# A change to a kernel

A Trainium2 kernel in raw Bass. Each change is traced through the code before it is run; then its result is given, and at the end why.

## The inputs

The reference program's inputs, by name, type and shape:

~~~text
x: float32 [6250, 16]
src: int32 [200000]
dst: int32 [200000]
edge_attr_16: float32 [200000, 16]
edge_weight: float32 [200000]
L2_gnn_W_msg: float32 [16, 256]
L2_gnn_b_msg: float32 [256]
L2_gnn_W_attn: float32 [16, 256]
L2_gnn_b_attn: float32 [256]
L3_gnn_W1: float32 [16, 32]
L3_gnn_b1: float32 [32]
L3_gnn_W2: float32 [32, 64]
L3_gnn_b2: float32 [64]
L3_gnn_W3: float32 [64, 128]
L3_gnn_b3: float32 [128]
L3_gnn_Wl1: float32 [128, 64]
L3_gnn_bl1: float32 [64]
L3_gnn_Wl2: float32 [64, 32]
L3_gnn_bl2: float32 [32]
L3_gnn_Wl3: float32 [32, 16]
L3_gnn_bl3: float32 [16]
~~~

## The kernel

This version passes the check below. Parts that the changes do not touch are left out, as marked.

~~~python
from contextlib import ExitStack
import concourse.bass as bass
from concourse import mybir
P = 128
# ... lines 5 to 10 stand in the diff
SLOTS = 8
EPS = 1e-5
BIG = 2e38
PAD_SCORE = -1e30
class SelfOrder:
    def __init__(self, eng, sem, base=0):
        self.eng, self.sem, self.n, self.i, self.per = eng, sem, base, None, 0
    def enter(self, i, per):
        self.i, self.per, self.start = i, per, self.n
# ... lines 20 to 27 left out
def hold(eng, sem, value):
    eng.wait_ge(sem, value)
    eng.nop(nofuse=True)
def bc(ap, axis, n):
    ap = ap.unsqueeze(axis)
    shape = list(ap.shape)
    shape[axis] = n
    return ap.broadcast_to(shape)
def gnn_program(nc, x, src, dst, edge_attr, edge_weight, W_msg, b_msg, W_attn, b_attn,
                W1, b1, W2, b2, W3, b3, Wl1, bl1, Wl2, bl2, Wl3, bl3, out):
    N, F = x.shape
    E = src.shape[0]
    A = -(-N // P)
    NP = A * P
# ... lines 42 to 44 left out
    U = 3
    TILES = -(-(OCTETS + NP) // P)
# ... lines 47 to 49 left out
    C = F * F
    AH = NP // 8
    EP = 125
# ... lines 53 to 58 stand in the diff
    ONES0 = len(ATTR_PARTS) * F
    PAD0 = ONES0 + 3
    KX = PAD0 + 1
    REC = 3 * C
    assert E % SLOTS == 0 and E % EP == 0 and EC % (2 * HG) == 0 and EC % (2 * CH) == 0 and F == 16 and C == 256
    dram = lambda name, shape, dt=F32: nc.dram_tensor(name, shape, dt).ap()
    info_d = dram("node_info", (NP, 4))
    h1_d, h2_d = dram("h1", (NP, F)), dram("h2", (NP, F))
    first_h_d = dram("first_edges_h", (E + NP, F))
# ... lines 68 to 73 stand in the diff
    by_part = lambda v: v.rearrange("(p c) -> p c", p=EP)
    nodes = lambda d: d.rearrange("(a b) f -> b a f", b=P)
    top = ExitStack()
    with top:
        n_names = [0]
        def alloc(ctx):
            def sb(name, shape, dt=F32):
                n_names[0] += 1
                return ctx.enter_context(nc.sbuf_tensor(f"{name}_{n_names[0]}", shape, dt))
            def ps(name, shape, dt=F32):
                n_names[0] += 1
                return ctx.enter_context(nc.psum_tensor(f"{name}_{n_names[0]}", shape, dt))
            return sb, ps
        def sem(name):
            return top.enter_context(nc.semaphore(name))
        sb, _ = alloc(top)
        iota = sb("iota", [P, AH])
        part = sb("part", [P, 1])
        ident = sb("ident", [P, P])
        ident_h = sb("ident_h", [P, P], BF16)
        before = sb("before", [P, P])
# ... lines 95 to 102 left out
        src_e = sb("src_e", [P, EC + 2 * CH], I32)
# ... lines 104 to 113 left out
        dinv = sb("dinv", [P, A])
        dinv_node = sb("dinv_node", [P, A])
# ... lines 116 to 122 stand in the diff
        n_landed = [0] * RING
        def mend_index(order, to, n_first, part, length, spare, some, alone):
# ... lines 125 to 131 left out
        def carry_over(order, last, whole, carry, width, n, bufs, sems, turn):
            tail, whole_t, carry_t, shifted, psT, psN, psC = bufs
# ... lines 134 to 144 left out
        def carry_over_pe(pe, last, whole, width, n, bufs, sems, turn):
            tail, whole_t, carry_t, shifted, psT, psN, psC = bufs
            s_end, s_endT, s_car, s_carT = sems
            pe.wait_ge(s_end, turn + 1)
            nc.tensor.transpose(psT[0:width, 0:n], last[0:n, :], ident[0:n, 0:n])
            nc.tensor.transpose(psN[0:width, 0:n], whole[0:n, 0:1].broadcast_to([n, width]),
                                ident[0:n, 0:n]).then_inc(s_endT, 1)
            pe.wait_ge(s_car, turn + 1)
            nc.tensor.transpose(psC[0:n, 0:width], shifted[:, 0:n], ident[0:width, 0:width]).then_inc(s_carT, 1)
        def edge_sums(name, width, table):
# ... lines 155 to 160 stand in the diff
                vals = sb("vals", [P, 2, ch, width])
                sums = sb("sums", [P, 2, ch, width])
                idx = sb("idx", [P, 2, CH], I32)
# ... lines 164 to 182 stand in the diff
                    if table is not None:
# ... lines 184 to 190 stand in the diff
                    for k in range(2):
                        pool.wait_ge(s_w[k], w0 + 16 * (nch // 2 + 1))
                    pool.wait_ge(s_blanked, turn * 16 + 16)
                    nc.gpsimd.indirect_dma_start(mended[0:EP, :], None, R,
                                                 bass.IndirectOffsetOnAxis(mend_e[0:EP, 0:1], 0)).then_inc(s_old, 16)
                    pool.wait_ge(s_new, turn + 1)
                    nc.gpsimd.indirect_dma_start(R, bass.IndirectOffsetOnAxis(mend_e[0:EP, 0:1], 0),
                                                 mended[0:EP, :], None).then_inc(s_mended, 16)
                    pool.wait_ge(s_mended, turn * 16 + 16)
                @block.sync
                def _(sp):
                    sp.wait_ge(s_blank, turn + 1)
# ... lines 203 to 208 stand in the diff
                                sp.dma_start(vals[0:EP, k, :, :],
# ... lines 210 to 217 stand in the diff
                    nc.vector.memset(blank[:, :], 0.0).then_inc(s_blank, 1)
                    order(nc.vector.memset(last[:, :], 0.0))
                    for k in range(2):
# ... lines 221 to 230 stand in the diff
                                for f8 in range(8):
                                    f = bass.ds(g * 8 + f8, 1)
# ... lines 233 to 237 left out
                            if table is not None:
                                nc.vector.tensor_copy(idx[0:EP, k, :],
                                                      src_e[0:EP, bass.ds(n * CH + 2 * CH, CH)]).then_inc(s_free, 1)
                            order(nc.vector.memset(tick[:, :], 0.0))
                            nc.vector.tensor_copy(last[0:EP, :], sums[0:EP, k, ch - 1, :]).then_inc(s_sum, 1)
                            hold(dve, s_sum, n + (sum0 + 1))
                        order.leave(nch // 2)
                    carry_over(order, last, whole_e, carry, width, EP, bufs, sems, turn)
                    dve.wait_ge(s_old, turn * 16 + 16)
                    nc.vector.tensor_tensor(mended[0:EP, :], mended[0:EP, :], carry[0:EP, :], ALU.add).then_inc(s_new, 1)
# ... lines 248 to 253 stand in the diff
            with ctx:
                sb, _ = alloc(ctx)
# ... lines 256 to 258 left out
                iters = A // RING
# ... lines 260 to 263 left out
                def _(pool):
                    with pool.Fori(0, iters) as i:
                        for j in range(RING):
                            hold(pool, idx_ready, i * RING + (base + j + 1))
                            nc.gpsimd.indirect_dma_start(
                                ring[:, j, :], None, table,
                                bass.IndirectOffsetOnAxis(idx[:, j:j + 1], 0)).then_inc(landed[j], 16)
# ... lines 271 to 291 left out
        ctx = ExitStack()
# ... lines 293 to 326 left out
            def _(pool):
                nc.gpsimd.iota(iota_i[:, :], [[1, AH]], 0, 0)
                nc.gpsimd.iota(part_i[:, :], [[0, 1]], 0, 1)
                nc.gpsimd.iota(nid_i[:, :], [[P, A]], 0, 1).then_inc(s_iota, 1)
# ... lines 331 to 404 left out
                hot_t = sb("hot_t", [P, 2, TILES])
                p_of = sb("p_of", [P, A])
                t_of = sb("t_of", [P, A])
                tab = sb("tab", [P, A, 4])
# ... lines 409 to 424 left out
                def _(pool):
                    nc.gpsimd.iota(p245_i[:, :], [[TILES, P + 1]], 0, 0).then_inc(s_i, 1)
# ... lines 427 to 500 left out
                def _(sp):
                    sp.wait_ge(s_tab, 1)
                    sp.dma_start(nodes(info_d), tab[:, :, :]).then_inc(s_tabw, 16)
                    sp.wait_ge(s_tabw, 16)
# ... lines 505 to 532 left out
                def _(pool):
                    nc.gpsimd.iota(rid_i[:, :], [[1, TILES]], 0, TILES).then_inc(s_r, 1)
                    run(pool)
# ... lines 536 to 567 left out
                def _(pool):
                    run(pool)
# ... lines 570 to 591 left out
        def normalise(order, act_sem, act_done, act_n, sbufs, table):
            mean, var, sq = sbufs
# ... lines 594 to 601 left out
            nc.vector.engine_nop().then_inc(act_sem, 1)
            dve.wait_ge(act_done, act_n)
            nc.vector.reciprocal(dinv[:, :], var[:, 1, :])
            order(nc.vector.reciprocal(mean[:, :], var[:, 0, :]))
# ... lines 606 to 641 stand in the diff
            (cnt,) = more
            order(nc.vector.tensor_scalar(cnt[:, :], deg[:, :], 1.0, None, ALU.max))
# ... lines 644 to 650 stand in the diff
            by_src = ps("by_src", [P, 2, 512])
            halves = ((0, 512), (512, AH - 512))
            GC = 8
# ... lines 654 to 657 left out
            with ctx:
# ... lines 659 to 669 left out
                def _(sp):
                    sp.wait_ge(s_zero, 1)
                    flat = first_h_d[0:E, :].rearrange("(p g c) f -> p g (c f)", p=EP, g=8)
                    for g in range(8):
                        sp.dma_start(flat[:, g, :], zeros[0:EP, :]).then_inc(s_clear, 16)
# ... lines 675 to 689 left out
                def _(dve):
# ... lines 691 to 702 left out
                    with dve.Fori(0, A // RING - 1) as i:
                        for j in range(RING):
# ... lines 705 to 707 left out
                            nc.vector.tensor_copy(rows[:, j:j + 1, :], table[:, a, :]).then_inc(s_put, 1)
                    steps["dve"] = order.n
            ctx = ExitStack()
            with ctx:
                sb, _ = alloc(ctx)
# ... lines 713 to 719 stand in the diff
                hd = sb("hd", [P, CH, F])
                num, den = sb("num", [P, CH, F]), sb("den", [P, CH, F])
# ... lines 722 to 727 left out
                s_lhs, s_hot, s_mm = sem("msgs_ready"), sem("hot_src_ready"), sem("scattered")
                s_z, s_wt = sem("zeros_ready"), sem("weight_in")
                s_hs, s_fh = [sem(f"src_h_in{k}") for k in range(2)], [sem(f"first_h_in{k}") for k in range(2)]
                s_free, s_fill = sem("src_h_used"), sem("dst_h_filled")
                block = ctx.enter_context(nc.Block())
                @block.gpsimd
                def _(pool):
                    with pool.Fori(0, NCH // 2) as i:
                        for k in range(2):
                            hold(pool, s_free, i * 2 + (k + 1))
                            for c in range(CH):
                                nc.gpsimd.indirect_dma_start(
                                    hs[0:EP, k, c, :], None, h1_d,
                                    bass.IndirectOffsetOnAxis(idx[0:EP, k, c:c + 1], 0)).then_inc(s_hs[k], 16)
                @block.sync
                def _(sp):
                    sp.dma_start(weight[0:EP, :], by_part(edge_weight)).then_inc(s_wt, 16)
                    rows = first_h_d[0:E, :].rearrange("(p c) f -> p c f", p=EP)
                    with sp.Fori(0, NCH // 2) as i:
                        for k in range(2):
                            n = i * 2 + k
                            hold(sp, s_fill, n + 1)
                            sp.dma_start(first_h[0:EP, k, :, :], rows[:, bass.ds(n * CH, CH), :]).then_inc(s_fh[k], 16)
# ... lines 751 to 810 left out
                def _(pe):
# ... lines 812 to 815 left out
                    with pe.Fori(0, NCH // 2) as i:
                        for kg in range(2 * GROUPS):
                            hold(pe, s_lhs, i * (2 * GROUPS) + (kg + 1))
                            for c in range(GC):
# ... lines 820 to 825 left out
                                last.then_inc(s_mm, 1)
                    for h, (h0, hn) in enumerate(halves):
                        nc.tensor.matmul(by_src[:, h, 0:hn], zero[:, 0:P], zero[:, 0:hn], start=False, stop=True,
                                         skip_group_check=True)
# ... lines 830 to 836 stand in the diff
                s_fl, s_tr, s_tc, s_w = sem("flat"), sem("turned"), sem("turned_copied"), sem("sums_written")
                block = ctx.enter_context(nc.Block())
                @block.vector
                def _(dve):
                    nc.vector.tensor_copy(flat[:, 0:512], by_src[:, 0, :])
                    nc.vector.tensor_copy(flat[:, 512:AH], by_src[:, 1, 0:AH - 512]).then_inc(s_fl, 1)
                    for c in range(7):
                        dve.wait_ge(s_tr, c + 1)
                        nc.vector.tensor_copy(turned[:, c, :], psT[c % 2][0:AC, 0:P]).then_inc(s_tc, 1)
                @block.tensor
                def _(pe):
                    pe.wait_ge(s_fl, 1)
                    for c in range(7):
                        if c >= 2:
                            pe.wait_ge(s_tc, c - 1)
                        nc.tensor.transpose(psT[c % 2][0:AC, 0:P], flat[:, c * AC:(c + 1) * AC], ident[:, :]).then_inc(s_tr, 1)
                @block.sync
                def _(sp):
                    sp.wait_ge(s_tc, 7)
                    sp.dma_start(s1_d.rearrange("(c q) w -> q c w", c=7), turned[:, :, :]).then_inc(s_w, 16)
                    sp.wait_ge(s_w, 16)
                    sp.dma_start(node_sums[:, :, :],
                                 s1_d.rearrange("h (l f) -> (h l) f", f=F).rearrange("(a b) f -> b a f", b=P)).then_inc(s_w, 16)
                    sp.wait_ge(s_w, 32)
        def add_layer1(order, more):
            u, v = more
            order(nc.vector.tensor_scalar(u[:, :, :], table[:, :, :], -0.2, 1.0, ALU.mult, ALU.add))
            order(nc.vector.tensor_tensor(u[:, :, :], u[:, :, :], table[:, :, :], ALU.mult))
            order(nc.vector.tensor_scalar(v[:, :, :], table[:, :, :], -1.0, None, ALU.add))
# ... lines 866 to 872 stand in the diff
            rec = [sb(f"rec{j}", [P, REC]) for j in range(U)]
            sums_of = lambda r: r[:, 0:2 * C]
            max_of = lambda r: r[:, 2 * C:REC]
            by_chan = lambda ap: ap.rearrange("p (i w o) -> p i w o", w=2, o=F)
            chan = lambda ap: ap.rearrange("p (i o) -> p i o", o=F)
# ... lines 878 to 934 left out
            with ctx:
                sb, ps = alloc(ctx)
# ... lines 937 to 942 left out
                idx = sb("idx", [P, U, SLOTS + 1], I32)
                hfix = sb("hfix", [P, SLOTS, F])
# ... lines 945 to 951 stand in the diff
                psW = ps("psW", [P, 6, 512])
                psT = ps("psT", [P, SLOTS, P], BF16)
                psS = ps("psS", [P, 512])
                s_w0, s_w = sem("wcat_parts_made"), sem("wcat_in")
                s_wi = sem("wcat_float_in")
                s_ext, s_extT, s_extC = sem("ext_made"), sem("ext_turned"), sem("ext_t_ready")
                s_mm, s_wf = sem("weights_made"), sem("weights_used")
                s_sub, s_exp, s_e1 = sem("shifted_scores"), sem("exps_made"), sem("terms_made")
                s_sum, s_rec = sem("terms_added"), sem("record_made")
                s_out = [sem(f"record_written{j}") for j in range(U)]
                s_blank = sem("spare_records_blank")
# ... lines 963 to 1047 left out
                def _(act):
# ... lines 1049 to 1053 left out
                    def turned(to):
# ... lines 1055 to 1059 left out
                    with act.Fori(0, ITERS // 2) as i:
                        for jj in range(2 * U):
                            j, k = jj % U, jj % 2
                            n = i * (2 * U) + jj
# ... lines 1064 to 1070 stand in the diff
                                nc.scalar.activation(sc, sc, ACT.Exp).then_inc(s_exp, 1)
                            hold(act, s_sum, n + 2)
                            nc.scalar.copy(sums_of(rec[(j + 2) % U]), psS[:, :]).then_inc(s_rec, 1)
                            build(i * 2, jj + AHEAD, (j + AHEAD) % U)
                    act.wait_ge(s_sum, TILES + 2)
                    nc.scalar.copy(sums_of(rec[(TILES - 1) % U]), psS[:, :]).then_inc(s_rec, 1)
                @block.vector
                def _(dve):
                    order = SelfOrder(dve, dve_step, steps["dve"])
# ... lines 1080 to 1085 stand in the diff
                    nc.vector.engine_nop().then_inc(s_extT, U)
                    nc.vector.engine_nop().then_inc(s_wf, 4)
                    nc.vector.engine_nop().then_inc(s_sum, 1)
                    nc.vector.engine_nop().then_inc(s_rec, 1)
# ... lines 1090 to 1095 left out
                    for whole, pieces in ((w_all, w_part), (b_all, b_part)):
                        for v in range(3):
                            order(nc.vector.tensor_copy(pieces[v][:, :, :, :], whole[:, :, :, :]))
# ... lines 1099 to 1108 stand in the diff
                            at = bass.ds(n, 1)
                            now, e = rec[j], e12[k]
# ... lines 1111 to 1116 left out
                            for q in range(4):
                                hold(dve, s_mm, n * 4 + (q + 1))
                                pair = psW[:, 2 * (q % 3):2 * (q % 3) + 2, :].rearrange("p b (i c) -> p (b i) c", i=F)
                                nc.vector.tensor_tensor(
# ... lines 1121 to 1132 stand in the diff
                                nc.vector.tensor_tensor(sc, sc, mb, ALU.subtract).then_inc(s_sub, 1)
                            for h in range(2):
# ... lines 1135 to 1145 stand in the diff
                sb, ps = alloc(ctx)
                HALF = C // P
                first = sb("first", [P, REC])
                ends = sb("ends", [P, 3, C])
# ... lines 1150 to 1160 left out
                s_e, s_et, s_x, s_xe, s_it, s_i, s_y, s_ye, s_rw, s_ro, s_old = (
# ... lines 1162 to 1166 left out
                def _(pool):
                    nc.gpsimd.indirect_dma_start(first[:, :], None, rec_d,
                                                 bass.IndirectOffsetOnAxis(mend_q[:, 0:1], 0)).then_inc(s_old, 16)
                    pool.wait_ge(s_rw, 1)
                    nc.gpsimd.indirect_dma_start(rec_d, bass.IndirectOffsetOnAxis(mend_q[:, 0:1], 0),
                                                 first[:, :], None).then_inc(s_ro, 16)
                    pool.wait_ge(s_ro, 16)
# ... lines 1174 to 1186 left out
                def _(act):
                    act.wait_ge(s_x, 1)
                    nc.scalar.activation(fade_t[:, :, :], fade_t[:, :, :], ACT.Exp)
                    nc.scalar.activation(part_t[:, :, :], part_t[:, :, :], ACT.Exp).then_inc(s_xe, 1)
                    act.wait_ge(s_y, 1)
                    nc.scalar.activation(f_a[:, :], f_a[:, :], ACT.Exp)
                    nc.scalar.activation(f_b[:, :], f_b[:, :], ACT.Exp).then_inc(s_ye, 1)
                @block.vector
                def _(dve):
# ... lines 1196 to 1226 left out
                    for n in range(3 * HALF):
                        ins = nc.vector.tensor_copy(into[:, n // HALF, (n % HALF) * P:(n % HALF + 1) * P], blk(psI, n))
# ... lines 1229 to 1242 left out
            def take_quotient(order, bufs, a, row):
                quot, total = bufs
                sums = by_chan(row[:, 0:2 * C])
# ... lines 1246 to 1251 left out
        def add_attn(order, more):
            order(nc.vector.tensor_tensor(xc[:, :, :], xc[:, :, :], node_sums[:, :, :], ALU.add))
# ... lines 1254 to 1261 stand in the diff
                ws = [sb(f"w{n}", list(w.shape)) for n, (w, _) in enumerate(layers)]
                bs = [sb(f"b{n}", [w.shape[1], 1]) for n, (w, _) in enumerate(layers)]
# ... lines 1264 to 1266 left out
                psA = ps("psA", [P, 2, 512])
                psB = ps("psB", [P, 2, 512])
# ... lines 1269 to 1278 stand in the diff
                        sp.dma_start(ws[n][:, :], w).then_inc(s_w, 16)
                        sp.dma_start(bs[n][:, :], b.rearrange("(f z) -> f z", z=1)).then_inc(s_w, 16)
                @block.vector
                def _(dve):
                    order = SelfOrder(dve, dve_step, steps["dve"])
                    with dve.Fori(0, iters) as i:
                        order.enter(i, 1)
# ... lines 1286 to 1325 stand in the diff
                        last.then_inc(s_bk, 1)
        lay3 = ExitStack()
        with lay3:
            sb, _ = alloc(lay3)
# ... lines 1330 to 1335 stand in the diff
                edge_totals(f"g{k}", width, sums[k])
# ... lines 1337 to 1343 stand in the diff
                        block = ctx.enter_context(nc.Block())
                        @block.sync
                        def _(sp):
                            sp.dma_start(nodes(z_d[k + 1]), z[k + 1][:, :, :]).then_inc(s_zw, 16)
                            sp.wait_ge(s_zw, 16)
# ... lines 1349 to 1355 stand in the diff
                block = ctx.enter_context(nc.Block())
                @block.sync
                def _(sp):
                    whole_a = N // P
                    sp.dma_start(out[0:whole_a * P, :].rearrange("(a b) f -> b a f", b=P),
                                 xc[:, 0:whole_a, :]).then_inc(s_out, 16)
                    sp.dma_start(out[whole_a * P:N, :], xc[0:N - whole_a * P, whole_a, :]).then_inc(s_out, 16)
                    sp.wait_ge(s_out, 32)
# ... lines 1364 to 1379 left out
~~~

## The check

Each version is built for the chip and then run in the instruction-level simulator with its race detector on. The run must end, and the outputs must be finite and agree with the reference within bounds. A version can fail by a data race, a semaphore race, a deadlock, NaN or inf, wrong values, a read of memory that it has not written, or a refusal by the build. The simulator fills memory that was never written with NaN and refuses most reads of bytes that still belong to an earlier tile.

## Change 1, to the kernel above

~~~diff
--- before.py
+++ after.py
@@ -5,6 +5,7 @@
 F32 = mybir.dt.float32
 I32 = mybir.dt.int32
 BF16 = mybir.dt.bfloat16
+FP16 = mybir.dt.float16
 ALU = mybir.AluOpType
 ACT = mybir.ActivationFunctionType
 AX = mybir.AxisListType
@@ -53,6 +54,9 @@
     EC = E // EP
     CH = 40
     NCH = EC // CH
+    AC = AH // 7
+    PE_COLS = {1: 16, 2: 10, 4: 5}
+    AH_COLS = EC + 2 * CH + (-(EC + 2 * CH)) % P
     RING = 7
     HG = 16
     ATTR_PARTS, W_PARTS = (0, 0, 0, 1, 1, 2), (0, 1, 2, 0, 1, 0)
@@ -68,6 +72,7 @@
     z_d = [dram(f"z{k}", (NP, f)) for k, f in enumerate((F, 2 * F, 4 * F))]
     R_d = {k: dram(f"edge_sums_{k}", (E + P, f)) for k, f in (("mean", F), ("g0", F), ("g1", 2 * F), ("g2", 4 * F))}
     rec_d = dram("softmax_rows", (ROWS + P, REC))
+    ah_d = dram("source_ah", (AH_COLS, EP), FP16)
     ext_d = dram("attr_parts", (OCTETS, SLOTS * KX), BF16)
     s1_d = dram("source_sums", (AH, P))
     src_oct = src.rearrange("(m s) -> m s", s=SLOTS)
@@ -116,7 +121,7 @@
         dve_step = sem("dve_step")
         act_step = sem("act_step")
         steps = {"dve": 0, "act": 0}
-        edge_sems = {}
+        edge_sems, pe_sems, pe_base = {}, [], [0] * 5
         idx_ready = sem("idx_ready")
         n_idx = [0]
         landed = [sem(f"landed{j}") for j in range(RING)]
@@ -155,6 +160,12 @@
             R = R_d[name]
             ch = CH if table is not None else 5 * CH
             nch = EC // ch
+            by_pe = 0 if table is None else PE_COLS[width // F]
+            by_dma = CH - by_pe
+            BC = 4 if by_pe % 4 == 0 else 5
+            BATCHES = by_pe // BC
+            TW = 8 * width
+            banks = -(-3 * TW // 512)
             ctx = ExitStack()
             with ctx:
                 sb, ps = alloc(ctx)
@@ -164,19 +175,40 @@
                 last = sb("last", [P, width])
                 carry, mended = sb("carry", [P, width]), sb("mended", [P, width])
                 blank, tick = sb("blank", [P, width]), sb("tick", [P, 1])
+                ends = ps("ends", [P, 512])
                 bufs = (sb("tail", [width, P]), sb("whole", [width, P]), sb("carry_t", [width, P]),
-                        sb("shifted", [width, P]), ps("psT", [P, 512]), ps("psN", [P, 512]), ps("psC", [P, 512]))
+                        sb("shifted", [width, P]), ends[:, 0:P], ends[:, P:2 * P], ends[:, 2 * P:3 * P])
                 if (table is None) not in edge_sems:
                     kind = "attr" if table is None else "conv"
-                    edge_sems[table is None] = [0] + [sem(f"{kind}_{n}") for n in (
+                    edge_sems[table is None] = [0, 0] + [sem(f"{kind}_{n}") for n in (
                         "values0", "values1", "values_used", "sums_made", "sums_written0", "sums_written1", "blank", "blanked",
                         "old_rows", "new_rows", "mended", "ends", "ends_turned", "carried", "carry_turned")]
-                (turn, s_val0, s_val1, s_free, s_sum, s_w0, s_w1, s_blank, s_blanked, s_old, s_new, s_mended,
+                (_, turn, s_val0, s_val1, s_free, s_sum, s_w0, s_w1, s_blank, s_blanked, s_old, s_new, s_mended,
                  *sems) = edge_sems[table is None]
-                edge_sems[table is None][0] += 1
+                edge_sems[table is None][1] += 1
                 s_val, s_w = (s_val0, s_val1), (s_w0, s_w1)
-                per = 16 * (CH if table is not None else 1)
-                val0, free0, sum0, w0 = (turn * n for n in (per * nch // 2, nch + 2, nch, 16 * (nch // 2 + 1)))
+                per = 16 * (by_dma if table is not None else 1)
+                if by_pe:
+                    tab_f = sums[0:AC, :, :, :].rearrange("p k c f -> p (k c f)")[:, 0:AH // AC * TW].rearrange(
+                        "p (c w) -> p c w", w=TW)
+                    tab = sb("tab", [AC, AH // AC, 3, TW], BF16)
+                    rowb = sb("rowb", [AC, 2, by_pe * EP], FP16)
+                    hot_t = [sb(f"hot_t{k}", [AC, AH // AC, BC * EP], BF16) for k in range(2)]
+                    mask = sb("mask", [P, by_pe, 8])
+                    masked = sb("masked", [P, 3, 8, width])
+                    psG = [ps(f"psG{k}", [P, banks * 512]) for k in range(2)]
+                    if not pe_sems:
+                        pe_sems.extend(sem(f"conv_{n}") for n in (
+                            "table_in", "table_split", "rows_in0", "rows_in1", "rows_used", "hots_made", "picked",
+                            "picks_used"))
+                    s_tab, s_split, s_row0, s_row1, s_rowfree, s_hot, s_pick, s_pfree = pe_sems
+                    s_row = (s_row0, s_row1)
+                    (row0, rfree0, hot0, pick0, pfree0) = pe_base
+                    for n, more in enumerate((16 * (nch // 2 + 1), nch + (BATCHES == 1), nch * BATCHES + 1, nch * by_pe, nch * by_pe + 2)):
+                        pe_base[n] += more
+                free0, sum0, w0 = (turn * n for n in (nch + 2, nch, 16 * (nch // 2 + 1)))
+                val0 = edge_sems[table is None][0]
+                edge_sems[table is None][0] += per * nch // 2
                 block = ctx.enter_context(nc.Block())
                 @block.gpsimd
                 def _(pool):
@@ -184,7 +216,7 @@
                         with pool.Fori(0, nch // 2) as i:
                             for k in range(2):
                                 hold(pool, s_free, i * 2 + (free0 + k + 1))
-                                for c in range(ch):
+                                for c in range(by_dma):
                                     nc.gpsimd.indirect_dma_start(
                                         vals[0:EP, k, c, :], None, table,
                                         bass.IndirectOffsetOnAxis(idx[0:EP, k, c:c + 1], 0)).then_inc(s_val[k], 16)
@@ -203,6 +235,10 @@
                     sp.dma_start(R[E:E + P, :], blank[:, :]).then_inc(s_blanked, 16)
                     rows = R[0:E, :].rearrange("(p c) f -> p c f", p=EP)
                     attr = edge_attr.rearrange("(p c) f -> p c f", p=EP)
+                    if by_pe:
+                        sp.dma_start(tab_f[:, :, :], table.rearrange("(c p l) f -> p c (l f)", p=AC, l=8)).then_inc(s_tab, 16)
+                        for k in range(2):
+                            sp.dma_start(rowb[:, k, :], ah_rows(k * CH + by_dma, by_pe)).then_inc(s_row[k], 16)
                     with sp.Fori(0, nch // 2) as i:
                         if table is None:
                             for k in range(2):
@@ -210,8 +246,14 @@
                                              attr[:, bass.ds(i * (2 * ch) + k * ch, ch), :]).then_inc(s_val[k], 16)
                         for k in range(2):
                             n = i * 2 + k
+                            if by_pe:
+                                hold(sp, s_rowfree, n + (rfree0 + 1))
+                                sp.dma_start(rowb[:, k, :], ah_rows(n * CH + (2 * CH + by_dma), by_pe)).then_inc(s_row[k], 16)
                             hold(sp, s_sum, n + (sum0 + 1))
                             sp.dma_start(rows[:, bass.ds(n * ch, ch), :], sums[0:EP, k, :, :]).then_inc(s_w[k], 16)
+                    if by_pe:
+                        for k in range(2):
+                            sp.wait_ge(s_row[k], row0 + 16 * (nch // 2 + 1))
                 @block.vector
                 def _(dve):
                     order = SelfOrder(dve, dve_step, steps["dve"])
@@ -221,10 +263,50 @@
                         if table is not None:
                             nc.vector.tensor_copy(idx[0:EP, k, :], src_e[0:EP, k * CH:(k + 1) * CH]).then_inc(s_free, 1)
                         nc.vector.engine_nop().then_inc(s_w[k], 16)
+                    if by_pe:
+                        nc.vector.engine_nop().then_inc(s_pfree, 2)
+                        dve.wait_ge(s_tab, turn * 16 + 16)
+                        for v in range(3):
+                            order(nc.vector.tensor_copy(tab[:, :, v, :], tab_f[:, :, :]))
+                            order(nc.vector.tensor_tensor(tab_f[:, :, :], tab_f[:, :, :], tab[:, :, v, :], ALU.subtract))
+                        nc.vector.engine_nop().then_inc(s_split, 1)
+                    def make_hots(to, k, b):
+                        for c in range(AH // AC):
+                            ins = nc.vector.tensor_scalar(hot_t[to][:, c, :], rowb[:, k, b * BC * EP:(b + 1) * BC * EP],
+                                                           ah_id[0:AC, c:c + 1], None, ALU.is_equal)
+                        ins.then_inc(s_hot, 1)
+                    if by_pe:
+                        dve.wait_ge(s_row[0], row0 + 16)
+                        make_hots(0, 0, 0)
+                        if BATCHES == 1:
+                            nc.vector.engine_nop().then_inc(s_rowfree, 1)
                     with dve.Fori(0, nch // 2) as i:
-                        order.enter(i, 2)
+                        order.enter(i, 2 * (2 + by_pe if by_pe else 1))
                         for k in range(2):
                             n = i * 2 + k
+                            if by_pe:
+                                order(nc.vector.tensor_tensor(mask[0:EP, :, :], bc(bl_e[0:EP, bass.ds(n * CH + by_dma, by_pe)], 2, 8),
+                                                              bc(iota[0:EP, 0:8], 1, by_pe), ALU.is_equal))
+                            for b in range(BATCHES):
+                                nb, nk = (b + 1) % BATCHES, k if b + 1 < BATCHES else 1 - k
+                                if nk != k:
+                                    hold(dve, s_row[nk], (i + k) * 16 + (row0 + 16))
+                                make_hots((k * BATCHES + b + 1) % 2, nk, nb)
+                                if nb == BATCHES - 1:
+                                    nc.vector.engine_nop().then_inc(s_rowfree, 1)
+                                for c in range(BC):
+                                    col = b * BC + c
+                                    x = col % 2 if by_pe % 2 == 0 else (k * by_pe + col) % 2
+                                    hold(dve, s_pick, n * by_pe + (pick0 + col + 1))
+                                    m = bc(bc(mask[0:EP, col, :], 1, 3), 3, width)
+                                    order(nc.vector.tensor_tensor(
+                                        masked[0:EP, :, :, :],
+                                        psG[x][0:EP, 0:3 * TW].rearrange("p (v l f) -> p v l f", v=3, l=8), m, ALU.mult))
+                                    nc.vector.tensor_reduce(vals[0:EP, k, by_dma + col, :],
+                                                            masked[0:EP, :, :, :].rearrange("p v l f -> p f (v l)"),
+                                                            AX.X, ALU.add).then_inc(s_pfree, 1)
+                            if by_pe:
+                                hold(dve, s_pfree, n * by_pe + (pfree0 + 2 + by_pe))
                             hold(dve, s_val[k], i * per + (val0 + per))
                             hold(dve, s_w[k], i * 16 + (w0 + 16))
                             with dve.Fori(0, width // 8) as g:
@@ -248,6 +330,23 @@
                     steps["dve"] = order.n
                 @block.tensor
                 def _(pe):
+                    if by_pe:
+                        pe.wait_ge(s_split, turn + 1)
+                        with pe.Fori(0, nch // 2) as i:
+                            for kb in range(2 * BATCHES):
+                                hold(pe, s_hot, i * (2 * BATCHES) + (hot0 + kb + 1))
+                                for c in range(BC):
+                                    col = kb * BC + c
+                                    x = col % 2
+                                    hold(pe, s_pfree, i * (2 * by_pe) + (pfree0 + col + 1))
+                                    for bank in range(banks):
+                                        f0, f1 = bank * 512, min(3 * TW, bank * 512 + 512)
+                                        for a in range(AH // AC):
+                                            ins = nc.tensor.matmul(
+                                                psG[x][0:EP, f0:f1], hot_t[kb % 2][:, a, c * EP:(c + 1) * EP],
+                                                tab[:, a, :, :].rearrange("p v w -> p (v w)")[:, f0:f1],
+                                                start=(a == 0), stop=(a == AH // AC - 1))
+                                    ins.then_inc(s_pick, 1)
                     carry_over_pe(pe, last, whole_e, width, EP, bufs, sems, turn)
         def gather_nodes(table, index, width, take, n_order=0, scratch=None):
             ctx = ExitStack()
@@ -606,36 +705,42 @@
             order(nc.vector.tensor_tensor(mean[:, :], mean[:, :], is_node[:, :], ALU.mult))
             order(nc.vector.tensor_tensor(table[:, :, :], table[:, :, :], bc(mean[:, :], 2, F), ALU.mult))
             order(nc.vector.tensor_scalar(table[:, :, :], table[:, :, :], 0.0, None, ALU.max))
-        def node_stage(name, before_norm, sb_extra, table, table_d, after_norm=None):
+        stage_sems = []
+        def node_stage(before_norm, sb_extra, table, table_d, after_norm=None):
             ctx = ExitStack()
             with ctx:
                 sb, _ = alloc(ctx)
                 mean, var, sq = sb("mean", [P, A]), sb("var", [P, 2, A]), sb("sq", [P, A, F])
                 more = sb_extra(sb)
-                s_var, s_std, s_tab, s_w = (sem(f"{name}_var"), sem(f"{name}_std"), sem(f"{name}_table"),
-                                            sem(f"{name}_written"))
+                if not stage_sems:
+                    stage_sems.extend([0] + [sem(f"norm_{n}") for n in ("var", "std", "table", "written")])
+                turn, s_var, s_std, s_tab, s_w = stage_sems
+                stage_sems[0] += 1
                 block = ctx.enter_context(nc.Block())
                 @block.vector
                 def _(dve):
                     order = SelfOrder(dve, dve_step, steps["dve"])
                     before_norm(order, more)
-                    normalise(order, s_var, s_std, 1, (mean, var, sq), table)
+                    normalise(order, s_var, s_std, turn + 1, (mean, var, sq), table)
                     if after_norm:
                         after_norm(order, more)
                     nc.vector.engine_nop().then_inc(s_tab, 1)
                     steps["dve"] = order.n
                 @block.scalar
                 def _(act):
-                    act.wait_ge(s_var, 1)
+                    act.wait_ge(s_var, turn + 1)
                     nc.scalar.activation(var[:, :, :], var[:, :, :], ACT.Sqrt).then_inc(s_std, 1)
                 @block.sync
                 def _(sp):
-                    sp.wait_ge(s_tab, 1)
+                    sp.wait_ge(s_tab, turn + 1)
                     sp.dma_start(nodes(table_d), table[:, :, :]).then_inc(s_w, 16)
-                    sp.wait_ge(s_w, 16)
+                    sp.wait_ge(s_w, turn * 16 + 16)
         sb, _ = alloc(top)
         node_sums = sb("node_sums", [P, A, F])
         table = sb("table", [P, A, F])
+        def ah_rows(c0, n):
+            cols = bass.ds(c0, n) if not isinstance(c0, int) else slice(c0, c0 + n)
+            return ah_d[cols, :].rearrange("c p -> (c p)").unsqueeze(0).broadcast_to([AC, n * EP])
         edge_sums("mean", F, None)
         edge_totals("mean", F, node_sums)
         def add_mean(order, more):
@@ -644,7 +749,7 @@
             order(nc.vector.reciprocal(cnt[:, :], cnt[:, :]))
             order(nc.vector.tensor_tensor(node_sums[:, :, :], node_sums[:, :, :], bc(cnt[:, :], 2, F), ALU.mult))
             order(nc.vector.tensor_tensor(xc[:, :, :], xc[:, :, :], node_sums[:, :, :], ALU.add))
-        node_stage("norm1", add_mean, lambda sb: (sb("cnt", [P, A]),), table, h1_d)
+        node_stage(add_mean, lambda sb: (sb("cnt", [P, A]),), table, h1_d)
         lay1 = ExitStack()
         with lay1:
             sb, ps = alloc(lay1)
@@ -713,7 +818,7 @@
                 BF = lambda name, shape: sb(name, shape, BF16)
                 ah_i = sb("ah_i", [P, EC], I32)
                 ah, bl = sb("ah", [P, EC]), sb("bl", [P, EC])
-                iota_h = sb("iota_h", [P, AH], mybir.dt.float16)
+                iota_h = sb("iota_h", [P, AH], FP16)
                 weight = sb("weight", [P, EC])
                 idx = sb("idx", [P, 2, CH], I32)
                 hs, first_h = sb("hs", [P, 2, CH, F]), sb("first_h", [P, 2, CH, F])
@@ -830,7 +935,6 @@
             ctx = ExitStack()
             with ctx:
                 sb, ps = alloc(ctx)
-                AC = AH // 7
                 flat = sb("flat", [P, AH])
                 turned = sb("turned", [AC, 7, P])
                 psT = [ps(f"psT{k}", [P, 512]) for k in range(2)]
@@ -866,7 +970,7 @@
             order(nc.vector.tensor_tensor(u[:, :, :], u[:, :, :], v[:, :, :], ALU.mult))
             order(nc.vector.scalar_tensor_tensor(u[:, :, :], u[:, :, :], 0.1, node_sums[:, :, :], ALU.add, ALU.add))
             order(nc.vector.tensor_tensor(xc[:, :, :], xc[:, :, :], u[:, :, :], ALU.add))
-        node_stage("norm2", add_layer1, lambda sb: (sb("u", [P, A, F]), sb("v", [P, A, F])), table, h2_d)
+        node_stage(add_layer1, lambda sb: (sb("u", [P, A, F]), sb("v", [P, A, F])), table, h2_d)
         lay2 = ExitStack()
         with lay2:
             sb, _ = alloc(lay2)
@@ -945,7 +1049,8 @@
                 ext = sb("ext", [P, U, SLOTS, KX], BF16)
                 ext_t = sb("ext_t", [P, U, SLOTS, P], BF16)
                 e12 = [sb(f"e12{k}", [P, SLOTS, F, 2, F]) for k in range(2)]
-                m_oct, m_prev, fade = sb("m_oct", [P, C]), sb("m_prev", [P, C]), sb("fade", [P, C])
+                m_oct, m_prev = sb("m_oct", [P, C]), sb("m_prev", [P, C])
+                fade = [sb(f"fade{k}", [P, C]) for k in range(2)]
                 faded = sb("faded", [P, 2 * C])
                 reset = sb("reset", [P, TILES])
                 blank = sb("blank", [P, REC])
@@ -1064,7 +1169,7 @@
                             hold(act, s_extT, n + (U + 2))
                             turned((j + 1) % U)
                             hold(act, s_sub, n * 3 + 1)
-                            nc.scalar.activation(fade[:, :], fade[:, :], ACT.Exp).then_inc(s_exp, 1)
+                            nc.scalar.activation(fade[k][:, :], fade[k][:, :], ACT.Exp).then_inc(s_exp, 1)
                             for h in range(2):
                                 hold(act, s_sub, n * 3 + (h + 2))
                                 sc = e12[k][:, 4 * h:4 * h + 4, :, 0, :].rearrange("p s i o -> p (s i) o")
@@ -1080,6 +1185,9 @@
                     def next_idx(j, src_col, octet_col):
                         nc.vector.tensor_copy(idx[:, j:j + 1, 0:SLOTS], src_col)
                         nc.vector.tensor_copy(idx[:, j, SLOTS:SLOTS + 1], octet_col).then_inc(idx_ready, 1)
+                    def fade_sums(j, k):
+                        nc.vector.tensor_tensor(by_chan(faded[:, :]), by_chan(sums_of(rec[j])),
+                                                bc(chan(fade[k][:, :]), 2, 2), ALU.mult).then_inc(s_e1, 1)
                     for j in range(U):
                         next_idx(j, src_q[:, j:j + 1, :], octet[:, j:j + 1])
                         nc.vector.engine_nop().then_inc(s_out[j], 16)
@@ -1099,10 +1207,12 @@
                             order(nc.vector.tensor_tensor(whole[:, :, :, :], whole[:, :, :, :], pieces[v][:, :, :, :], ALU.subtract))
                     nc.vector.engine_nop().then_inc(s_w0, 1)
                     nc.vector.memset(max_of(rec[U - 1]), -BIG / 2)
-                    nc.vector.memset(faded[:, :], 0.0).then_inc(s_e1, 3)
+                    nc.vector.memset(sums_of(rec[1]), 0.0)
+                    nc.vector.memset(fade[1][:, :], 0.0)
+                    nc.vector.memset(faded[:, :], 0.0).then_inc(s_e1, 2)
                     order(nc.vector.tensor_scalar(reset[:, :], starts[:, :], -BIG, None, ALU.mult))
                     with dve.Fori(0, ITERS // 2) as i:
-                        order.enter(i, 4 * 2 * U)
+                        order.enter(i, 3 * 2 * U)
                         for jj in range(2 * U):
                             j, k = jj % U, jj % 2
                             n = i * (2 * U) + jj
@@ -1121,12 +1231,14 @@
                                     e[:, 2 * q:2 * q + 2, :, :, :].rearrange("p s i w o -> p (s i) (w o)"), pair,
                                     bc(hfix[:, 2 * q:2 * q + 2, :].rearrange("p s i -> p (s i)"), 2, 2 * F),
                                     ALU.mult).then_inc(s_wf, 1)
+                            hold(dve, s_rec, n + 1)
+                            fade_sums((j + 1) % U, 1 - k)
                             hold(dve, s_wf, n * 4 + 8)
                             order(nc.vector.tensor_reduce(chan(m_oct[:, :]), e[:, :, :, 0, :].rearrange("p s i o -> p i o s"),
                                                           AX.X, ALU.max))
                             hold(dve, s_out[j], i * 32 + (16 + 16 * (jj // U)))
                             order(nc.vector.tensor_tensor(max_of(now), m_prev[:, :], m_oct[:, :], ALU.max))
-                            nc.vector.tensor_tensor(fade[:, :], m_prev[:, :], max_of(now), ALU.subtract).then_inc(s_sub, 1)
+                            nc.vector.tensor_tensor(fade[k][:, :], m_prev[:, :], max_of(now), ALU.subtract).then_inc(s_sub, 1)
                             mb = bc(chan(max_of(now)), 1, 4)
                             for h in range(2):
                                 sc = e[:, 4 * h:4 * h + 4, :, 0, :]
@@ -1135,11 +1247,9 @@
                                 hold(dve, s_exp, n * 3 + (h + 2))
                                 ex, e1 = (e[:, 4 * h:4 * h + 4, :, w, :].rearrange("p s i o -> p (s i) o") for w in range(2))
                                 nc.vector.tensor_tensor(e1, e1, ex, ALU.mult).then_inc(s_e1, 1)
-                            hold(dve, s_rec, n + 2)
-                            nc.vector.tensor_tensor(by_chan(faded[:, :]), by_chan(sums_of(rec[(j + 2) % U])),
-                                                    bc(chan(fade[:, :]), 2, 2), ALU.mult).then_inc(s_e1, 1)
-                            order(nc.vector.tensor_copy(m_oct[:, 0:1], fade[:, 0:1]))
                         order.leave(ITERS // 2)
+                    dve.wait_ge(s_rec, TILES + 1)
+                    fade_sums((TILES - 2) % U, (TILES - 1) % 2)
                     steps["dve"] = order.n
             ctx = ExitStack()
             with ctx:
@@ -1254,8 +1364,9 @@
         def scale_z(order, more):
             order(nc.vector.tensor_tensor(dinv_node[:, :], dinv[:, :], is_node[:, :], ALU.mult))
             order(nc.vector.tensor_tensor(table[:, :, :], table[:, :, :], bc(dinv[:, :], 2, F), ALU.mult))
-        node_stage("norm3", add_attn, lambda sb: (), table, z_d[0], scale_z)
-        def dense(name, f0, z_in, sums, layers, emit, width):
+        node_stage(add_attn, lambda sb: (), table, z_d[0], scale_z)
+        dense_sems, dense_base = [], [0] * 4
+        def dense(f0, z_in, sums, layers, emit, width):
             ctx = ExitStack()
             with ctx:
                 sb, ps = alloc(ctx)
@@ -1269,10 +1380,15 @@
                 psC = ps("psC", [P, 512])
                 halves = ((0, 0, 512), (1, 512, RING * P - 512))
                 L = len(layers)
-                s_w, s_st, s_tr, s_ac, s_mm, s_bk = (sem(f"{name}_{n}") for n in (
-                    "weights", "staged", "turned", "activated", "multiplied", "turned_back"))
+                iters = A // RING
+                if not dense_sems:
+                    dense_sems.extend(sem(f"dense_{n}") for n in (
+                        "weights", "staged", "turned", "activated", "multiplied", "turned_back"))
+                s_w, s_st, s_tr, s_ac, s_mm, s_bk = dense_sems
+                w0, st0, ac0, mm0 = dense_base
+                for n, more in enumerate((32 * L, iters, iters * (L + 1), iters * L)):
+                    dense_base[n] += more
                 block = ctx.enter_context(nc.Block())
-                iters = A // RING
                 @block.sync
                 def _(sp):
                     for n, (w, b) in enumerate(layers):
@@ -1286,40 +1402,40 @@
                         a = bass.ds(i * RING, RING)
                         order(nc.vector.tensor_tensor(stage[:, :, :], sums[:, a, :], z_in[:, a, :], ALU.add))
                         nc.vector.tensor_tensor(stage[:, :, :], stage[:, :, :], bc(dinv[:, a], 2, f0), ALU.mult).then_inc(s_st, 1)
-                        hold(dve, s_bk, i + 1)
+                        hold(dve, s_bk, i + (st0 + 1))
                         emit(a, psC[:, 0:RING * width].rearrange("p (a f) -> p a f", f=width))
                         order.leave(iters)
                     order(nc.vector.engine_nop())
                     steps["dve"] = order.n
                 @block.scalar
                 def _(act):
-                    act.wait_ge(s_w, 32 * L)
+                    act.wait_ge(s_w, w0 + 32 * L)
                     with act.Fori(0, iters) as i:
-                        hold(act, s_tr, i + 1)
+                        hold(act, s_tr, i + (st0 + 1))
                         for h, c0, cn in halves:
                             last = nc.scalar.copy(acts[0][:, c0:c0 + cn], psA[0:f0, h, 0:cn])
                         last.then_inc(s_ac, 1)
                         for n in range(L):
-                            hold(act, s_mm, i * L + (n + 1))
+                            hold(act, s_mm, i * L + (mm0 + n + 1))
                             for h, c0, cn in halves:
                                 last = nc.scalar.activation(acts[n + 1][:, c0:c0 + cn], psB[0:dims[n + 1], h, 0:cn],
                                                             ACT.Relu, bias=bs[n][:, 0:1])
                             last.then_inc(s_ac, 1)
                 @block.tensor
                 def _(pe):
-                    pe.wait_ge(s_w, 32 * L)
+                    pe.wait_ge(s_w, w0 + 32 * L)
                     with pe.Fori(0, iters) as i:
-                        hold(pe, s_st, i + 1)
+                        hold(pe, s_st, i + (st0 + 1))
                         for a in range(RING):
                             last = nc.tensor.transpose(psA[0:f0, a // 4, (a % 4) * P:(a % 4 + 1) * P], stage[:, a, :], ident[:, :])
                         last.then_inc(s_tr, 1)
                         for n in range(L):
-                            hold(pe, s_ac, i * (L + 1) + (n + 1))
+                            hold(pe, s_ac, i * (L + 1) + (ac0 + n + 1))
                             for h, c0, cn in halves:
                                 last = nc.tensor.matmul(psB[0:dims[n + 1], h, 0:cn], ws[n][:, :], acts[n][:, c0:c0 + cn],
                                                         start=True, stop=True)
                             last.then_inc(s_mm, 1)
-                        hold(pe, s_ac, i * (L + 1) + (L + 1))
+                        hold(pe, s_ac, i * (L + 1) + (ac0 + L + 1))
                         for a in range(RING):
                             last = nc.tensor.transpose(psC[:, a * width:(a + 1) * width], acts[L][:, a * P:(a + 1) * P],
                                                        ident[0:width, 0:width])
@@ -1330,6 +1446,41 @@
             z = [table, sb("z1", [P, A, 2 * F]), sb("z2", [P, A, 4 * F])]
             sums = [node_sums, sb("sums1", [P, A, 2 * F]), sb("sums2", [P, A, 4 * F])]
             convs = ((W1, b1), (W2, b2), (W3, b3))
+            bl_e = sb("bl_e", [P, EC])
+            ah_id = sb("ah_id", [P, AH // AC])
+            ctx = ExitStack()
+            with ctx:
+                sb, ps = alloc(ctx)
+                ah_i, ah = sb("ah_i", [P, EC], I32), sb("ah", [P, AH_COLS])
+                turned = sb("turned", [P, AH_COLS // P, EP], FP16)
+                psA = [ps(f"psA{k}", [P, 512]) for k in range(2)]
+                s_ah, s_t, s_c, s_w = (sem(f"ah_{n}") for n in ("made", "turned", "copied", "written"))
+                block = ctx.enter_context(nc.Block())
+                @block.vector
+                def _(dve):
+                    order = SelfOrder(dve, dve_step, steps["dve"])
+                    order(nc.vector.memset(ah[:, EC:AH_COLS], 0.0))
+                    order(nc.vector.tensor_scalar(ah_i[:, :], src_e[:, 0:EC], 3, None, ALU.logical_shift_right))
+                    order(nc.vector.tensor_copy(ah[:, 0:EC], ah_i[:, :]))
+                    nc.vector.engine_nop().then_inc(s_ah, 1)
+                    nc.vector.scalar_tensor_tensor(bl_e[:, :], ah[:, 0:EC], -8.0, src_e[:, 0:EC], ALU.mult, ALU.add)
+                    order(nc.vector.tensor_scalar(ah_id[:, :], iota[:, 0:AH // AC], float(AC), part[:, 0:1], ALU.mult, ALU.add))
+                    for n in range(AH_COLS // P):
+                        dve.wait_ge(s_t, n + 1)
+                        nc.vector.tensor_copy(turned[:, n, :], psA[n % 2][:, 0:EP]).then_inc(s_c, 1)
+                    steps["dve"] = order.n
+                @block.tensor
+                def _(pe):
+                    pe.wait_ge(s_ah, 1)
+                    for n in range(AH_COLS // P):
+                        if n >= 2:
+                            pe.wait_ge(s_c, n - 1)
+                        nc.tensor.transpose(psA[n % 2][:, 0:EP], ah[0:EP, n * P:(n + 1) * P], ident[0:EP, 0:EP]).then_inc(s_t, 1)
+                @block.sync
+                def _(sp):
+                    sp.wait_ge(s_c, AH_COLS // P)
+                    sp.dma_start(ah_d.rearrange("(n q) p -> q n p", q=P), turned[:, :, :]).then_inc(s_w, 16)
+                    sp.wait_ge(s_w, 16)
             for k in range(3):
                 width = F << k
                 edge_sums(f"g{k}", width, z_d[k])
@@ -1337,7 +1488,7 @@
                 if k < 2:
                     def emit(a, ps, k=k):
                         nc.vector.tensor_tensor(z[k + 1][:, a, :], ps, bc(dinv_node[:, a], 2, 2 * F << k), ALU.mult)
-                    dense(f"conv{k}", width, z[k], sums[k], [convs[k]], emit, 2 * width)
+                    dense(width, z[k], sums[k], [convs[k]], emit, 2 * width)
                     s_zw = sem(f"z{k + 1}_written")
                     ctx = ExitStack()
                     with ctx:
@@ -1349,7 +1500,7 @@
                 else:
                     def emit(a, ps):
                         nc.vector.tensor_tensor(xc[:, a, :], xc[:, a, :], ps, ALU.add)
-                    dense("mlp", width, z[k], sums[k], [convs[k], (Wl1, bl1), (Wl2, bl2), (Wl3, bl3)], emit, F)
+                    dense(width, z[k], sums[k], [convs[k], (Wl1, bl1), (Wl2, bl2), (Wl3, bl3)], emit, F)
             s_out = sem("out_written")
             ctx = ExitStack()
             with ctx:
~~~

### Trace

1. The hunks, in order.
- FP16, AC, PE_COLS and AH_COLS are added, plus DRAM `ah_d` in fp16.
- `edge_sums` gets `by_pe` columns of each chunk picked by matmul: new `tab`, `rowb`, `hot_t`, `mask`, `masked`, `psG`, eight shared semaphores and running bases. `psT`, `psN` and `psC` become slices of one bank, `ends`.
- `node_stage` and `dense` share semaphores, with a turn or bases.
- `iota_h` is renamed in dtype only, and the local `AC` moves up.
- The softmax loop gets two `fade` buffers, and `faded` is made one trip later.
- A new block makes `ah_d`, `bl_e` and `ah_id`.

2. Shapes. TW is 128, 256, 512 for widths 16, 32, 64. `by_pe` is 16, 10, 5; BC is 4, 5, 5; BATCHES is 4, 2, 1; `banks` is 1, 2, 3. PSUM at width 64 takes 2*3 + 1 = 7 of 8 banks. Each matmul writes `f0:f1`, at most 512 fp32, inside one bank. The Trainium skill's PSUM page sets that limit.

3. Does `tab_f` fit in `sums`? `sums` holds 80*width words per partition and `tab_f` needs 7*8*width = 56*width. DVE waits `s_tab` at turn*16+16, splits with every step ordered, and only later writes `sums`. PE reads `tab`, after `s_split`. It fits, and nobody reads the overwritten view.

4. Index arithmetic. The table is viewed as "(c p l) f" with p=AC, l=8, so node>>3 is c*AC+p. `ah_id` is iota*AC + part, the same number. `bl_e` is src - 8*ah, compared with iota 0..7. Row order in `ah_d` is (column, partition), matching `hot_t[..., c*EP:(c+1)*EP]`. The integers are small enough for fp16 (`AH - 512` is at most one 512-column half). Three bf16 parts times a one-hot sum to the fp32 value in the 24-element reduce.

5. Hot buffers. `s_hot` gets 1 before the loop and 1 per batch; the base adds nch*BATCHES + 1. PE waits hot0+kb+1: trip 0 needs 1, already made. At batch kb DVE writes buffer (kb+1)%2, last read by PE in batch kb-1. DVE has by then held `s_pick` for all columns of batch kb-1, and matmuls complete in program order. With BATCHES 1, k=0 writes buffer 1 and k=1 writes buffer 0, which matches `hot_t[kb % 2]`.

6. `psG` handoff. `s_pfree` starts at +2. PE column 0 waits 1, column 1 waits 2, column 2 waits 3, the reduce of column 0. That reduce follows the ordered multiply that reads `psG`. For `by_pe` 5, PE uses col 0..9 modulo 2 and DVE uses (k*5+col)%2: k=1, col 0 gives 1 on both sides. The base nch*by_pe+2 equals the increments. The final hold before the sums, n*by_pe+2+by_pe, covers the last reduce.

7. Is `masked` overwritten while the previous reduce reads it? The next multiply is on the same in-order queue and does not wait for that reduce. The Trainium skill's PSUM page describes a strict FIFO, and the stale case on its VectorE page is read-after-write; here a later instruction's writes follow the earlier instruction's reads in the pipe. The read-after-write, multiply to reduce, carries `order`.

8. Row buffers. Slots 0 and 1 are filled first. For n, SP waits `s_rowfree` n+1, then loads row n+2. With BATCHES 4 the free comes at b=2 of n, after the last use of row n. With BATCHES 1 an extra free precedes the loop and the base counts it. DVE's wait for slot 1 at i=0 is 16, for slot 0 at k=1 is 32; the last is 20*16+16 if nch is 40, equal to the fills on slot 0. A slot's next fill follows DVE's wait for its previous fill, so no two DMAs share a count. The largest column read ends at EC+2*CH, within AH_COLS, whose tail is memset. SP waits for `sums` only after issuing row n+2, so no cycle forms.

9. Other counts in `edge_sums`. Orders per trip are 2*(mask + by_pe + tick). `s_val` gets 16*by_dma per slot per trip, and val0 accumulates exactly that despite differing widths. For "mean", `by_pe` is 0, BATCHES is 0, and the old path remains with 2 orders. The gather writes `vals` below `by_dma`, DVE the rest, so the two never overlap.

10. One bank `ends`. `psT` and `psN` are written before `s_endT`; `psC` is written after PE waits `s_car`. Could DVE still read `psT` or `psN` then? The DVE lines are left out; `shifted` is produced before `s_car`, and an ordered chain from `psT`/`psN` leads there by the visible names. A transpose clears bits, not neighbouring data, as the skill's PSUM page says.

11. Shared semaphores. `node_stage` makes one increment of each count per turn, with waits turn+1 and turn*16+16. `dense` adds 32L, iters, iters*(L+1) and iters*L; `s_tr`, `s_st` and `s_bk` each make iters and use st0. All bases are read before being raised. Semaphores fall by 20 and rise by 12.

12. Softmax counts. Formerly `s_e1` started at 3, then each n added two e1 and one faded. Now it starts at 2; at n the faded of n-1 brings 3n+3, e1 brings 3n+4 and 3n+5. The sequence PE sees is unchanged. At n=0 `fade_sums(1, 1)` reads zeroed `rec[1]` and `fade[1]`, ordered by the reset step, with `s_rec` at 1. At n, `s_rec` n+1 is the copy of record n-2, slot (n+1)%3. After the loop the wait TILES+1 gives record TILES-2 and parity (TILES-1)%2, matching jj=5.

13. Can the delay deadlock? The faded of n-1 now follows `s_mm` of n. PE must issue weights n before terms n-1. Its lines are left out, but the counts make it likely: ACT in trip n waits `s_sum` n+2 for record n-1, a zero record precedes trip 0, and one more sum follows the loop. With that order, `s_rec` n+1 needs only faded of n-2, issued in trip n-1.

14. Softmax overwrites. `faded` is rewritten after `s_rec` n+1, which follows PE's sum of record n-2. `fade[k]` was exponentiated before `s_exp` 3n+2, held in trip n, and is rewritten at n+2 after its read at n+1. Orders drop from 4 to 3 with the removed copy.

15. The new `ah` block. Each `psA` half is reused after `s_c` n-1, and `ah_d` is waited before the block ends. It reads `src_e` on all 128 partitions; who writes rows 125 to 127 is in left-out lines.

16. Space. At width 64 the additions in `edge_sums` are 21504 + 2500 + 17500 + 6144 + 160 bytes with AC 112, after the softmax buffers are freed. No total can be formed.

17. Forecast: no fault is established. The riskiest new access is the late `faded`, closed by `hold(dve, s_rec, n + 1)` and the unchanged `s_e1` sequence. The residue is the unseen PE order and the `src_e` rows. A pass is expected.

Verdict before the run: it passes the check (chance of passing: 80 in 100).

### Result

The version failed with a data race.

~~~text
RaceCondition: Single-core race (core 0)
WRITE(masked_231) without proper synchronization with prior op READ(masked_231) which is DVE instruction #9784, but this WRITE is only synchronized with DVE instructions through #9783.
Prior Instruction I-6839 : DVE TensorReduce wait:S[dve_step]>=R[DVE_tmp_6836] out=[dt.float32@vals_213_set+384:[[1280, 125], [1, 16]]] in=[dt.float32@masked_231_set:[[384, 125], [1, 16], [16, 24]]] op=AluOpType.add axis=AxisListType.X  update:S[conv_picks_used]++1
Current Instruction I-6844 : DVE TensorTensor out=[dt.float32@masked_231_set:[[384, 125], [1, 384]]] in=[dt.float32@psG1_233_set:[[512, 125], [1, 384]], dt.float32@mask_230_set+8:[[128, 125], [0, 3], [1, 8], [0, 16]]] op=AluOpType.mult  update:S[dve_step]++1
~~~

## Trying a fix

The message sets the write of `masked_231` by multiply I-6844 against reduce I-6839, DVE instruction #9784, whose read it may overtake; synchronization reaches only #9783. The multiply goes through `order`, but the reduce only raises `s_pfree` (`conv_picks_used`). Before column `col`, DVE waits for `s_pick`. PE's matching `s_pfree` wait of `pfree0 + col + 1` includes two starting increments, so it proves reduces only through `col - 2`. Reduce `col - 1` still may be reading the single `masked`. The change's added column loop brings this in; step 7 wrongly took queue order as enough. Each multiply needs the preceding reduce's completion: `pfree0 + 2 + n * by_pe + col`. Waiting there keeps PE one column ahead and needs no second buffer. The final hold already covers the crossing into another chunk; the other printed buffer handoffs show no such gap.

~~~diff
--- before.py
+++ after.py
@@ -299,4 +299,5 @@
                                     x = col % 2 if by_pe % 2 == 0 else (k * by_pe + col) % 2
                                     hold(dve, s_pick, n * by_pe + (pick0 + col + 1))
+                                    hold(dve, s_pfree, n * by_pe + (pfree0 + 2 + col))
                                     m = bc(bc(mask[0:EP, col, :], 1, 3), 3, width)
                                     order(nc.vector.tensor_tensor(
~~~

The new wait counts exactly the two starting increments and every earlier reduce, so the multiply cannot overwrite `masked` during the preceding read. At column 0 of the first chunk it is met by the starting increments. It depends only on earlier DVE work, so it adds no cycle, and it changes no increment, base or allocation. The remaining risk is a fault that this race hid, such as a row-buffer handoff. Chance of passing: 85 in 100.

The patched version passed the check.

The pass shows that the added `s_pfree` wait closes the reported race and that the check meets no second fault, at any of the three widths. It was not run on a chip. It cures the fault by ordering each multiply after the preceding reduce. At column 0 of every chunk but the first, the wait repeats the closing hold of the chunk before. All of the change stays.

## Why change 1 failed

The rule comes from the checker's message: here, for these two DVE instructions, a write over bytes that the earlier one reads must be synchronized with that read, and queue order is not counted. Before the change there was no `masked`; every column of `vals` came by DMA, so there was no such tile to protect.

Chip harm is unsettled. The Trainium skill's VectorE page reports stale reads after a write with no wait between, which is the opposite order.

The trace in hindsight. Step 7 went wrong. It asked the exact question, whether `masked` is overwritten while the previous reduce reads it, then closed it with "a later instruction's writes follow the earlier instruction's reads in the pipe". A measurement of stale reads after a write does not show the opposite order safe, and a strict FIFO orders the queue without showing that a read has finished.

Step 6 held the needed count and stopped short: "column 2 waits 3, the reduce of column 0". So when DVE starts column 2, nothing has waited for the reduce of column 1. `psG` has two buffers and `masked` one, while both relied on the same handoff.

Step 17 then named the late `faded` as the riskiest new access, while the unproved claim of step 7 was not carried into the residue.

To carry over. When a loop writes one scratch tile again and again, count which earlier reader each write's waits reach, also where both instructions run on one engine. A handoff counted for a buffer of two slots does not cover a tile that has one. Queue order alone did not satisfy this checker for the write after the read.
